# A change to a kernel

A Trainium2 kernel in raw Bass. Each change is traced through the code before it is run; then its result is given, and at the end why.

## The inputs

From the reference program:

~~~python
kernel_name = 'mk_gnn_resnorm_d4_gnn_r8_3999c7'
~~~

The reference program's inputs, by name, type and shape:

~~~text
x: float32 [6250, 96]
src: int32 [106250]
dst: int32 [106250]
edge_attr_17: float32 [106250, 17]
edge_attr_32: float32 [106250, 32]
L0_gnn_W1: float32 [96, 17]
L0_gnn_b1: float32 [96]
L0_gnn_W2: float32 [96, 96]
L0_gnn_b2: float32 [96]
L0_gnn_Ws: float32 [96, 96]
L0_gnn_bs: float32 [96]
L0_gnn_Wn: float32 [96, 96]
L0_gnn_bn: float32 [96]
L1_gnn_W1: float32 [96, 96]
L1_gnn_b1: float32 [96]
L1_gnn_W2: float32 [96, 96]
L1_gnn_b2: float32 [96]
L1_gnn_gn1_w: float32 [96]
L1_gnn_gn1_b: float32 [96]
L1_gnn_gn1_a: float32 [96]
L1_gnn_gn2_w: float32 [96]
L1_gnn_gn2_b: float32 [96]
L1_gnn_gn2_a: float32 [96]
L2_gnn_W1_msg: float32 [96, 96]
L2_gnn_W1_edge: float32 [32, 96]
L2_gnn_W1_root: float32 [96, 96]
L2_gnn_b1: float32 [96]
L2_gnn_W2_msg: float32 [96, 96]
L2_gnn_W2_edge: float32 [32, 96]
L2_gnn_W2_root: float32 [96, 96]
L2_gnn_b2: float32 [96]
L3_gnn_W_lin: float32 [96, 96]
L3_gnn_b_lin: float32 [96]
L3_gnn_W_root: float32 [96, 96]
L3_gnn_b_root: float32 [96]
~~~

## The kernel

This version passes the check below. Parts that the changes do not touch are left out, as marked.

~~~python
import concourse.bass as bass
from concourse import mybir
from contextlib import ExitStack
P = 128
D = 96
N = 6250
E = 106250
ED0, ED2 = 17, 32
EPS = 1e-5
TILE = 128
TPC = 4
CHUNK = TILE * TPC
SLOTS = 8
BUFS = 4
ROUNDS = SLOTS // BUFS
CPH = 2
HALVES = SLOTS // CPH
HALF = CHUNK * CPH
STEP = CHUNK * SLOTS
ITERS = -(-E // STEP)
EP = ITERS * STEP
GT = 5
GROUP = GT * P
PAIRS = -(-N // (2 * GROUP))
GROUPS = 2 * PAIRS
NP = GROUPS * GROUP
NT = GROUPS * GT
BLK = 256
# ... lines 29 to 34 stand in the diff
STACK2 = PARTS * ED2
FLAT0 = ED0 * STEP // P
FLAT2 = ED2 * STEP // P
AHEAD = 2
FILTER, SUM, MAX = "filter", "sum", "max"
PASSES = [FILTER, SUM, SUM, MAX, MAX, SUM]
(M_W2_0, M_WS_0, M_WN_0, M_W1_1, M_W2_1, M_MSG1, M_ROOT1, M_MSG2, M_ROOT2, M_LIN, M_ROOT3) = range(11)
MATS = 11
(C_B1_0, C_B2_0, C_B_1, C_B_2, C_W_1, C_W_2, C_G_1, C_G_2, C_A_1, C_A_2) = range(10)
NCOL = 10
BF16_MAX = 3.3895313892515355e38
def at_least(engine, semaphore, value):
    if isinstance(value, int) and value <= 0:
        return
    engine.wait_ge(semaphore, value)
def settle(engine, tally):
    engine.sem_inc(tally, 1)
def before(i, k, lag):
    return i - (lag > k), (k - lag) % SLOTS
def within(g):
    return not isinstance(g, int) or 0 <= g < GROUPS
def over_groups(engine, step):
    for g in range(2):
        step(g, 0, g)
    with engine.Fori(1, PAIRS - 1) as j:
        for h in range(2):
            step(2 * j + h, j, h)
    for g in range(GROUPS - 2, GROUPS + 2):
        step(g, g // 2, g % 2)
def earlier(j, h, lag):
    return (j - 1 if lag > h else j) if lag < 2 else j - 1, (h - lag) % 2
def build(nc, x, mats, cols, edge_w, part_of, eye, node_ids, src_idx, dst_shifted, blk_first, ea17, ea32, out):
    f32, bf16, i32 = mybir.dt.float32, mybir.dt.bfloat16, mybir.dt.int32
    ALU, ACT, AX = mybir.AluOpType, mybir.ActivationFunctionType, mybir.AxisListType
    with ExitStack() as ctx:
        def sb(name, shape, dt=f32):
            return ctx.enter_context(nc.sbuf_tensor(name, shape, dt))
        def sem(name):
            return ctx.enter_context(nc.semaphore(name))
# ... lines 74 to 82 left out
        x1 = dram("x1", (NP, D))
        h1 = dram("h1", (NP, D))
        x2 = dram("x2", (NP, D))
        t3 = dram("t3", (NP, D))
        c1 = dram("c1", (NP, D))
        t4 = dram("t4", (NP, D))
        x3 = dram("x3", (NP, D))
        t5 = dram("t5", (NP, D))
# ... lines 91 to 97 left out
        w_stack = sb("w_stack", [STACK0, D], bf16)
        eye_sb = sb("eye_sb", [P, P])
        ids_sb = sb("ids_sb", [P, SEARCHES + 1])
        eps_sb = sb("eps_sb", [P, 1])
        def mat(m):
# ... lines 103 to 119 stand in the diff
        cap_sb = sb("cap_sb", [P, COLS], bf16)
# ... lines 121 to 139 left out
        mask_dinv = sb("mask_dinv", [P, NT])
        idx = [sb(f"idx{h}", [P, CPH * TPC], i32) for h in range(HALVES)]
        flags = [sb(f"flags{h}", [D, HALF], bf16) for h in range(HALVES)]
        edge_in = [sb(f"edge_in{h}", [STACK0, HALF], bf16) for h in range(HALVES)]
# ... lines 144 to 146 left out
        hid = [sb(f"hid{b}", [D + 1, CHUNK]) for b in range(2)]
        msg = [sb(f"msg{b}", [P, TPC * D]) for b in range(2)]
# ... lines 149 to 158 stand in the diff
        u = sb("u", [P, GT, D])
        y = [sb(f"y{h}", [P, GT, D]) for h in range(2)]
# ... lines 161 to 168 stand in the diff
        gn_mv = sb("gn_mv", [D, 2])
# ... lines 170 to 172 left out
            return gn[:, c:c + 1]
        bank = [ctx.enter_context(nc.psum_tensor(f"bank{b}", [P, 512], f32)) for b in range(8)]
        ps_x = [bank[0], bank[1]]
        ps_back = [bank[2], bank[3]]
        ps_hid = [bank[4], bank[5]]
        ps_w = [bank[6], bank[7]]
        ps_t = [bank[0], bank[1]]
        ps_t2 = [bank[2], bank[3]]
# ... lines 181 to 186 stand in the diff
        s_dst_in = sem("s_dst_in")
# ... lines 188 to 208 left out
        s_w_part = sem("s_w_part")
# ... lines 210 to 215 stand in the diff
        s_gath = [sem(f"s_gath{k}") for k in range(SLOTS)]
        s_hid = sem("s_hid")
        s_relu = sem("s_relu")
        s_w = sem("s_w")
        s_msg = sem("s_msg")
        s_xt = sem("s_xt")
        s_scan = sem("s_scan")
        s_back = sem("s_back")
        s_evac = sem("s_evac")
# ... lines 225 to 252 stand in the diff
                    "conv": by_conv, "conv_ev": by_conv, "conv_bn": by_conv, "gn": GN_STEPS * (conv is not None),
                    "relu": GROUPS * finish,
                }
                self.start = {name: counts.get(name, 0) for name in adds}
                for name, n in adds.items():
# ... lines 258 to 280 stand in the diff
        @block.sync
        def _(sp):
            def edge_pass(q, kind):
# ... lines 284 to 313 left out
                def load_flags(i, h):
                    e0 = ((i - q * ITERS) * HALVES + h) * HALF
                    sp.dma_start(flags[h][:], flag_row[:, bass.ds(e0, HALF)].to_broadcast([D, HALF])).then_inc(s_flags[h], 16)
# ... lines 317 to 322 left out
                def load_idx_behind(i, h):
                    i, h = (i, h + 1) if h + 1 < HALVES else (i + 1, 0)
                    for k in range(h * CPH, (h + 1) * CPH):
# ... lines 326 to 348 stand in the diff
                    for b in range(AHEAD):
# ... lines 350 to 358 left out
                    sp.wait_ge(s_parts_out0, 16 * AHEAD)
# ... lines 360 to 364 left out
                    sp.dma_start(dst_f.rearrange("(p c) a -> p (c a)", p=P), dst_cur_f[:]).then_inc(s_flag_out, 16)
                    sp.wait_ge(s_flag_made, 3)
                    sp.dma_start(cap_row.rearrange("a (p c) -> (a p) c", p=P), cap_sb[:]).then_inc(s_flag_out, 16)
# ... lines 368 to 381 stand in the diff
                        settle(sp, s_tally_sp)
# ... lines 383 to 390 left out
                if q == 1:
                    store_parts2(ITERS - 1)
                    sp.wait_ge(s_parts_out2, 16 * ITERS)
            def counts_shifted():
# ... lines 395 to 399 left out
                sp.dma_start(cnt_prev[:].rearrange("p (g t) -> p g t", t=GT),
# ... lines 401 to 416 stand in the diff
                edge_pass(q, kind)
# ... lines 418 to 423 left out
        def _(pool):
# ... lines 425 to 450 left out
            def fetch(q, ph):
# ... lines 452 to 456 left out
                for g in range(GROUPS):
                    if g >= 2:
                        pool.wait_ge(step[taken], ph.after(taken, g - 1))
                    for t in range(GT):
                        pool.indirect_dma_start(agg[g % 2][:, t, :], None, scan_rows,
                                                bass.IndirectOffsetOnAxis(ap=end_i[:, g * GT + t:g * GT + t + 1], axis=0)
                                                ).then_inc(pair["fetched"][g % 2], 16)
            for q, kind in enumerate(PASSES):
                edge_pass(q, kind)
                fetch(q, PHASES[q][0])
                last = PHASES[q][-1]
                table = "tab_out" if last.table is not None else "new_out"
                for h in range(2):
                    pool.wait_ge(pair[table][h], 16 * last.after(table, PAIRS))
        @block.tensor
        def _(pe):
            def edge_pass(q, kind):
                def hidden(i, k):
                    n, h, b = i * SLOTS + k, k // CPH, k % 2
                    lo = (k % CPH) * CHUNK
                    pe.wait_ge(s_edge[h], 16 * PARTS * (i + 1))
                    at_least(pe, s_relu, n - 1)
                    nc.tensor.matmul(ps_hid[b][0:D, :], w_stack[:], edge_in[h][:, lo:lo + CHUNK],
                                     start=True, stop=True).then_inc(s_hid, 1)
                def filters(i, k):
                    n, b = i * SLOTS + k, k % 2
                    pe.wait_ge(s_relu, n + 1)
                    at_least(pe, s_msg, n - 1)
                    for j in range(TPC):
                        m = nc.tensor.matmul(ps_w[b][:, j * D:(j + 1) * D], hid[b][:, j::TPC], mat(M_W2_0), start=True, stop=True)
                    m.then_inc(s_w, 1)
# ... lines 488 to 509 left out
                def backward(i, k):
                    n, b = i * SLOTS + k, k % 2
                    pe.wait_ge(s_scan, n + 1)
                    at_least(pe, s_evac, n - 1)
# ... lines 514 to 531 stand in the diff
                with pe.Fori(first + 1, last + 1) as i:
# ... lines 533 to 538 stand in the diff
            def transpose_tiles(dst, src, semaphore):
                for b, (a, e) in enumerate(TCUT):
                    for t in range(a, e):
                        m = nc.tensor.transpose(dst[b][0:D, (t - a) * P:(t - a + 1) * P], src[:, t, :], eye_sb[:])
                m.then_inc(semaphore, 1)
            def conv_phase(ph):
                def one(g, j, h):
                    if within(g):
                        pe.wait_ge(step["masked"], ph.after("masked", g + 1))
                        at_least(pe, step["agg_ev"], ph.after("agg_ev", g))
                        transpose_tiles(ps_t, aggm[h], step["agg_tr"])
                    if within(g - 1):
                        _, b = earlier(j, h, 1)
                        pe.wait_ge(step["agg_ev"], ph.after("agg_ev", g))
                        at_least(pe, step["conv_ev"], ph.after("conv_ev", g - 1))
                        for c in range(2):
                            m = nc.tensor.matmul(ps_c[c][0:D, 0:GROUP // 2], mat(ph.conv[0])[0:D, :],
# ... lines 556 to 577 stand in the diff
                    if ph.tmat is not None and within(g - 2):
                        pe.wait_ge(step[ph.made], ph.after(ph.made, g - 1))
                        at_least(pe, step["new_ev"], ph.after("new_ev", g - 2))
                        transpose_tiles(ps_t2, new[h], step["new_tr"])
                    if ph.wn is not None and within(g):
                        pe.wait_ge(step["masked"], ph.after("masked", g + 1))
                        at_least(pe, step["agg_ev"], ph.after("agg_ev", g))
                        transpose_tiles(ps_t, aggm[h], step["agg_tr"])
                    if (ph.finish or ph.wn is not None) and within(g - 1):
                        at_least(pe, step[ph.opening], ph.after(ph.opening, g - 2))
# ... lines 588 to 594 stand in the diff
                                m = nc.tensor.matmul(ps_z[b][:, t * D:(t + 1) * D], agg_t[b][:, t * P:(t + 1) * P], mat(ph.wn),
# ... lines 596 to 604 left out
                if ph.finish or ph.wn is not None or ph.tmat is not None:
                    over_groups(pe, one)
            pe.wait_ge(s_const, 96)
# ... lines 608 to 615 stand in the diff
                        conv_phase(ph)
# ... lines 617 to 619 left out
        def _(act):
            def edge_pass(q, kind):
                def hidden(i, k):
                    n, b = i * SLOTS + k, k % 2
                    act.wait_ge(s_hid, n + 1)
                    at_least(act, s_w, n - 1)
                    nc.scalar.activation(hid[b][0:D, :], ps_hid[b][0:D, :], ACT.Relu, bias=col(C_B1_0)).then_inc(s_relu, 1)
                def backward(i, k):
                    n, b, m = i * SLOTS + k, k % 2, k % BUFS
                    act.wait_ge(s_back, n + 1)
                    at_least(act, s_rows_out[m], 16 * (i * ROUNDS + k // BUFS))
                    nc.scalar.activation(back[m][:], ps_back[b][:, 0:TPC * D], ACT.Copy).then_inc(s_evac, 1)
                    act.wait_ge(s_evac, n + 1)
# ... lines 633 to 645 stand in the diff
                    for k in range(SLOTS):
                        chunk(i, k, SLOTS)
                for k in range(SLOTS - lag, SLOTS):
                    backward(last, k)
            def evacuate(dst, banks, semaphore):
                for b, (a, e) in enumerate(TCUT):
                    m = nc.scalar.activation(dst[0:D, a * P:e * P], banks[b][0:D, 0:(e - a) * P], ACT.Copy)
                m.then_inc(semaphore, 1)
            def conv_phase(ph):
                def one(g, j, h):
                    if within(g):
# ... lines 657 to 661 left out
                        m.then_inc(step["agg_ev"], 1)
                    if within(g - 1):
                        act.wait_ge(step["conv"], ph.after("conv", g))
# ... lines 665 to 668 left out
                over_groups(act, one)
# ... lines 670 to 692 stand in the diff
                        at_least(act, step["z"], ph.after("z", g - 1))
                        evacuate(agg_t[h], ps_t, step["agg_ev"])
                    if ph.tmat is not None and within(g - 2):
                        act.wait_ge(step["new_tr"], ph.after("new_tr", g - 1))
# ... lines 697 to 713 stand in the diff
                        at_least(act, pair["tab_out"][h], 16 * ph.after("tab_out", j - 1))
                        if ph.tscale:
                            for t in range(GT):
                                m = nc.scalar.activation(tab[h][:, t, :], ps_tab[:, t * D:(t + 1) * D], ACT.Copy,
                                                         scale=dinv[:, bass.ds((g - 2) * GT + t, 1)])
# ... lines 719 to 721 left out
                over_groups(act, one)
# ... lines 723 to 730 stand in the diff
# ... lines 731 to 737 left out
        def _(dve):
            def make_flags():
                dve.wait_ge(s_dst_in, 48)
                nc.vector.tensor_tensor(keep_sb[:], dst_cur[:], dst_prev[:], ALU.is_equal).then_inc(s_flag_made, 1)
                nc.vector.tensor_copy(dst_cur_f[:], dst_cur[:]).then_inc(s_flag_made, 1)
                dve.wait_ge(s_flag_made, 2)
                nc.vector.tensor_scalar(cap_half[:], keep_sb[:], -0.5, BF16_MAX, ALU.add, ALU.mult).then_inc(s_flag_half, 1)
                dve.wait_ge(s_flag_half, 1)
# ... lines 746 to 753 stand in the diff
# ... lines 754 to 819 left out
            def edge_pass(q, kind):
                op0, op1 = (ALU.min, ALU.max) if kind == MAX else (ALU.mult, ALU.add)
                def filtered(i, k):
                    n, b = i * SLOTS + k, k % 2
                    dve.wait_ge(s_w, n + 1)
                    dve.wait_ge(s_gath[k], 16 * TPC * (i + 1))
                    at_least(dve, s_xt, n - 1)
                    nc.vector.tensor_tensor(msg[b][:], ps_w[b][:, 0:TPC * D], rows[k][:], ALU.mult).then_inc(s_msg, 1)
                def reduce(i, k):
                    n, h, b = i * SLOTS + k, k // CPH, k % 2
                    lo = (k % CPH) * CHUNK
                    dve.wait_ge(s_xt, n + 1)
                    dve.wait_ge(s_flags[h], 16 * (i + 1))
                    at_least(dve, s_back, n + 1 - BUFS)
                    at_least(dve, s_scan, n)
                    nc.vector.tensor_tensor_scan(out=scan[k % BUFS][:], data0=flags[h][:, lo:lo + CHUNK], data1=ps_x[b][0:D, :],
                                                 initial=scan[(k - 1) % BUFS][:, CHUNK - 1:CHUNK], op0=op0, op1=op1
# ... lines 837 to 845 stand in the diff
                def iteration(i, behind, more):
# ... lines 847 to 862 left out
                    if q == 0:
                        split_layer0(i + AHEAD, 0)
                iteration(first, 0, True)
# ... lines 866 to 871 stand in the diff
                at_least(dve, step["agg_tr"], ph.after("agg_tr", g - 1))
                nc.vector.tensor_tensor(aggm[h][:], agg[h][:],
                                        mask[:, bass.ds(g * GT, GT)].unsqueeze(2).to_broadcast([P, GT, D]),
                                        ALU.mult).then_inc(step["masked"], 1)
            def conv_phase(ph):
                def one(g, j, h):
                    if within(g):
                        masked(ph, g, j, h)
                    if within(g - 2):
                        dve.wait_ge(step["conv_ev"], ph.after("conv_ev", g - 1))
                        for c in range(2):
                            n0 = (g - 2) * GROUP + c * (GROUP // 2)
                            width = min(GROUP // 2, N - n0) if isinstance(g, int) else GROUP // 2
                            m = nc.vector.bn_stats(conv_stats[:, bass.ds(2 * (g - 2) + c, 1), :].rearrange("d a s -> d (a s)"),
                                                   conv[:, bass.ds(n0, width)])
                        m.then_inc(step["conv_bn"], 1)
# ... lines 888 to 904 left out
            def node_phase(ph):
                def chain(g, j, h):
# ... lines 907 to 910 left out
                    if ph.has_pre:
# ... lines 912 to 914 left out
                        else:
                            scale = mask if ph.scale is None else ph.scale
                            dve.wait_ge(pair["fetched"][h], 16 * GT * ph.after("fetched", j + 1))
# ... lines 918 to 922 left out
                        m.then_inc(step["pre"], 1)
                        dve.wait_ge(step["pre"], ph.after("pre", g + 1))
                        now = z[:]
# ... lines 926 to 956 stand in the diff
                    settle(dve, s_tally_dve)
                    for t in range(GT):
# ... lines 959 to 969 stand in the diff
                    if within(g - 1):
                        chain(g - 1, *earlier(j, h, 1))
# ... lines 972 to 974 left out
# ... lines 975 to 990 stand in the diff
# ... lines 991 to 1042 left out
~~~

## The check

Each version is built for the chip and then run in the instruction-level simulator with its race detector on. The run must end, and the outputs must be finite and agree with the reference within bounds. A version can fail by a data race, a semaphore race, a deadlock, NaN or inf, wrong values, a read of memory that it has not written, or a refusal by the build. The simulator fills memory that was never written with NaN and refuses most reads of bytes that still belong to an earlier tile.

## Change 1, to the kernel above

~~~diff
--- before.py
+++ after.py
@@ -29,6 +29,9 @@
 NBLK = EP // BLK
 SEARCHES = ROUNDS * ITERS
 assert SEARCHES >= NT
+ROOT_SLOTS = 2
+NT_ROOM = ROOT_SLOTS * ITERS
+assert NT_ROOM >= NT and SLOTS == 4 * ROOT_SLOTS
 COLS = EP // P
 PARTS = 3
 STACK0 = 6 * ED0
@@ -103,17 +106,21 @@
             return mats_sb[:, m * D:(m + 1) * D]
         def col(c):
             return cols_sb[:, c:c + 1]
-        node_room = sb("node_room", [P, NP])
-        conv = node_room[0:D, :]
-        root_all = node_room[:, 0:NT * D].rearrange("p (n d) -> p n d", d=D)
-        early_room = sb("early_room", [P, NT * D])
-        sum_all = early_room[:].rearrange("p (n d) -> p n d", d=D)
+        rows_a = sb("rows_a", [P, NT_ROOM, D])
+        room_b = sb("room_b", [P, NT_ROOM * D])
+        rows_b = room_b[:].rearrange("p (n d) -> p n d", d=D)
         lo = [COLS, 2 * COLS] + [2 * COLS + (b + 1) * FLAT0 for b in range(AHEAD + 1)]
-        dst_cur_f, cap_half = early_room[:, 0:lo[0]], early_room[:, lo[0]:lo[1]]
-        raw0 = [early_room[:, lo[1 + b]:lo[2 + b]] for b in range(AHEAD)]
-        rest0 = early_room[:, lo[1 + AHEAD]:lo[2 + AHEAD]]
-        raw2, rest2 = early_room[:, 0:FLAT2], early_room[:, FLAT2:2 * FLAT2]
-        assert max(lo[2 + AHEAD], 2 * FLAT2) <= NT * D
+        dst_cur_f, cap_half = room_b[:, 0:lo[0]], room_b[:, lo[0]:lo[1]]
+        raw0 = [room_b[:, lo[1 + b]:lo[2 + b]] for b in range(AHEAD)]
+        rest0 = room_b[:, lo[1 + AHEAD]:lo[2 + AHEAD]]
+        assert lo[2 + AHEAD] <= NT * D
+        room_c = sb("room_c", [P, NP])
+        root_all = room_c[:, 0:NT_ROOM * D].rearrange("p (n d) -> p n d", d=D)
+        conv = room_c[0:D, :]
+        raw2, rest2 = room_c[:, 0:FLAT2], room_c[:, FLAT2:2 * FLAT2]
+        assert NT_ROOM * D <= NP
+        root_in = sb("root_in", [P, D])
+        root_t = sb("root_t", [D + 1, P])
         dst_cur = sb("dst_cur", [P, COLS], i32)
         dst_prev = sb("dst_prev", [P, COLS], i32)
         keep_sb = sb("keep_sb", [P, COLS], bf16)
@@ -149,10 +156,8 @@
         scan = [sb(f"scan{k}", [D, CHUNK]) for k in range(BUFS)]
         back = [sb(f"back{k}", [P, TPC * D]) for k in range(BUFS)]
         agg = [sb(f"agg{h}", [P, GT, D]) for h in range(2)]
-        own = [sb(f"own{h}", [P, GT, D]) for h in range(2)]
-        res_all = sb("res_all", [P, NT, D])
         aggm = [sb(f"aggm{h}", [P, GT, D]) for h in range(2)]
-        own_t = [sb(f"own_t{h}", [D + 1, GROUP]) for h in range(2)]
+        relu_t = [sb(f"relu_t{h}", [D, GROUP]) for h in range(2)]
         agg_t = [sb(f"agg_t{h}", [D + 1, GROUP]) for h in range(2)]
         new_t = sb("new_t", [D + 1, GROUP])
         z = sb("z", [P, GT, D])
@@ -161,8 +166,8 @@
         stats = sb("stats", [P, GT, 6])
         mv = [sb(f"mv{h}", [P, GT, 2]) for h in range(2)]
         std = sb("std", [P, GT])
-        rstd = sb("rstd", [P, GT])
-        shift = sb("shift", [P, GT])
+        rstd_all = sb("rstd_all", [P, NT_ROOM])
+        shift_all = sb("shift_all", [P, NT_ROOM])
         new = [sb(f"new{h}", [P, GT, D]) for h in range(2)]
         tab = [sb(f"tab{h}", [P, GT, D]) for h in range(2)]
         conv_stats = sb("conv_stats", [D, 2 * GROUPS, 6])
@@ -181,6 +186,8 @@
         ps_z = [bank[4], bank[5]]
         ps_tab = bank[6]
         ps_c = [bank[6], bank[7]]
+        ps_root_t = bank[6][0:D, TPC * D:TPC * D + P]
+        ps_root = bank[7][:, TPC * D:TPC * D + D]
         TCUT = [(0, 4), (4, GT)]
         s_const = sem("s_const")
         s_ones = sem("s_ones")
@@ -210,6 +217,11 @@
         s_w_stack = sem("s_w_stack")
         s_res = sem("s_res")
         s_sum = sem("s_sum")
+        s_root_in = sem("s_root_in")
+        s_root_tr = sem("s_root_tr")
+        s_root_ev = sem("s_root_ev")
+        s_root = sem("s_root")
+        s_root_out = sem("s_root_out")
         s_idx = [sem(f"s_idx{h}") for h in range(HALVES)]
         s_flags = [sem(f"s_flags{h}") for h in range(HALVES)]
         s_edge = [sem(f"s_edge{h}") for h in range(HALVES)]
@@ -225,28 +237,28 @@
         s_rows_out = [sem(f"s_rows_out{k}") for k in range(BUFS)]
         s_tally_sp, s_tally_pool, s_tally_dve = (sem(f"s_tally_{e}") for e in ("sp", "pool", "dve"))
         GN_STEPS = 9
-        pair = {name: [sem(f"n_{name}{h}") for h in range(2)] for name in ("fetched", "own", "new_out", "tab_out")}
+        pair = {name: [sem(f"n_{name}{h}") for h in range(2)] for name in ("fetched", "new_out", "tab_out")}
         step = {name: sem("n_" + name) for name in (
-            "masked", "agg_tr", "agg_ev", "own_tr", "own_ev", "root", "root_ev", "z", "pre", "u", "y", "bn", "mv", "std",
+            "masked", "agg_tr", "agg_ev", "z", "pre", "u", "y", "bn", "mv", "std",
             "rstd", "shift", "new", "new_tr", "new_ev", "tab", "tab_ev", "conv", "conv_ev", "conv_bn", "gn", "relu")}
         counts = {}
         class NodePhase:
-            def __init__(self, root=None, conv=None, wn=None, finish=False, act=None, norm=False, out=None, table=None,
-                         tmat=None, tscale=False, rest=None, scale=None, chain=(None,), made=None):
-                self.root, self.conv, self.wn, self.finish, self.act, self.norm = root, conv, wn, finish, act, norm
+            def __init__(self, conv=None, wn=None, finish=False, act=None, norm=False, out=None, table=None,
+                         tmat=None, tscale=False, rest=None, keep=None, keep_step=None, scale=None, chain=(None,), made=None):
+                self.conv, self.wn, self.finish, self.act, self.norm = conv, wn, finish, act, norm
                 self.out, self.table, self.tmat, self.tscale, self.rest, self.scale = out, table, tmat, tscale, rest, scale
                 self.has_pre, self.has_u = "pre" in chain, "u" in chain
                 self.opening, self.closing = chain[0], chain[-1]
                 self.made = made
-                self.fetches = root is None and not finish
+                self.keep, self.keep_step = keep, keep_step
+                self.fetches = not finish
                 self.masks = conv is not None or wn is not None
-                by_root, by_conv, by_mask = GROUPS * (root is not None), GROUPS * (conv is not None), GROUPS * self.masks
+                by_conv, by_mask = GROUPS * (conv is not None), GROUPS * self.masks
                 by_norm, by_table, rows_made = GROUPS * norm, GROUPS * (tmat is not None), out is not None
                 adds = {
-                    "fetched": PAIRS * self.fetches, "own": PAIRS * (root is not None),
+                    "fetched": PAIRS * self.fetches,
                     "new_out": PAIRS * rows_made, "tab_out": PAIRS * (table is not None),
                     "masked": by_mask, "agg_tr": by_mask, "agg_ev": by_mask,
-                    "own_tr": by_root, "own_ev": by_root, "root": by_root, "root_ev": by_root,
                     "z": GROUPS * (finish or wn is not None), "pre": GROUPS * self.has_pre, "u": GROUPS * self.has_u,
                     "y": by_norm, "bn": by_norm, "mv": by_norm, "std": by_norm, "rstd": by_norm, "shift": by_norm,
                     "new": by_norm, "new_tr": by_table, "new_ev": by_table, "tab": by_table, "tab_ev": by_table,
@@ -258,23 +270,22 @@
                     counts[name] = self.start[name] + n
             def after(self, name, n):
                 return self.start[name] + n
-        r0 = NodePhase(root=(x, M_WS_0))
-        n0 = NodePhase(wn=M_WN_0, act="relu", norm=True, rest=res_all, out=x1, chain=("pre", "y"), made="new")
+        n0 = NodePhase(wn=M_WN_0, act="relu", norm=True, rest=rows_a, keep=rows_b, keep_step="new", out=x1,
+                       chain=("pre", "y"), made="new")
         n1 = NodePhase(conv=(M_W1_1, C_B_1, C_W_1, C_G_1, C_A_1))
-        f1 = NodePhase(finish=True, rest=res_all, out=h1, chain=("u",), made="u")
+        f1 = NodePhase(finish=True, rest=rows_a, keep=rows_a, keep_step="u", out=h1, chain=("u",), made="u")
         n2 = NodePhase(conv=(M_W2_1, C_B_2, C_W_2, C_G_2, C_A_2))
-        f2 = NodePhase(finish=True, norm=True, rest=sum_all, out=x2, table=t3, tmat=M_MSG1, chain=("y",), made="new")
-        r3 = NodePhase(root=(x2, M_ROOT1))
-        n3 = NodePhase(act="leaky", out=c1, table=t4, tmat=M_MSG2, chain=("pre", "u"), made="u")
-        r4 = NodePhase(root=(c1, M_ROOT2))
-        n4 = NodePhase(act="leaky", norm=True, rest=res_all, out=x3, table=t5, tmat=M_LIN, tscale=True,
+        f2 = NodePhase(finish=True, norm=True, rest=rows_a, keep=rows_b, keep_step="y", table=t3, tmat=M_MSG1,
+                       chain=("y",), made="new")
+        n3 = NodePhase(act="leaky", keep=rows_a, keep_step="u", table=t4, tmat=M_MSG2, chain=("pre", "u"), made="u")
+        n4 = NodePhase(act="leaky", norm=True, rest=rows_b, keep=rows_b, keep_step="y", table=t5, tmat=M_LIN, tscale=True,
                        chain=("pre", "u", "y"), made="new")
-        r5 = NodePhase(root=(x3, M_ROOT3))
-        n5 = NodePhase(act="relu", norm=True, rest=res_all, out=out, scale=mask_dinv, chain=("pre", "y"), made="new")
-        ROOTS = [r0, None, None, r3, r4, r5]
+        n5 = NodePhase(act="relu", norm=True, rest=rows_b, keep=rows_a, keep_step="new", out=out, scale=mask_dinv,
+                       chain=("pre", "y"), made="new")
         PHASES = [[n0], [n1, f1], [n2, f2], [n3], [n4], [n5]]
-        RESIDUALS = [(x, res_all), (x1, res_all), (h1, sum_all), (x2, res_all), None, (x3, res_all)]
-        residual_count = [sum(r is not None for r in RESIDUALS[:q + 1]) for q in range(len(PASSES))]
+        ROOTS = [(rows_a, M_WS_0, False), None, None, (rows_b, M_ROOT1, True), (rows_a, M_ROOT2, False), (rows_b, M_ROOT3, True)]
+        def root_start(q):
+            return NT_ROOM * sum(r is not None for r in ROOTS[:q])
         def group_rows(table, g):
             return table[bass.ds(g * GROUP, GROUP), :].rearrange("(p t) d -> p t d", p=P)
         block = ctx.enter_context(nc.Block())
@@ -326,23 +337,6 @@
                         at_least(sp, s_gath[k], 16 * TPC * i)
                     settle(sp, s_tally_sp)
                     load_idx(i, h)
-                def load_node_rows():
-                    if RESIDUALS[q] is not None:
-                        source, target = RESIDUALS[q]
-                        sp.dma_start(target[:].rearrange("p (g t) d -> p g (t d)", t=GT),
-                                     source.rearrange("(g p t) d -> p g (t d)", p=P, t=GT)).then_inc(s_res, 16)
-                    if ROOTS[q] is None:
-                        return
-                    ph, rows_dram = ROOTS[q], ROOTS[q].root[0]
-                    def load_group(g, h):
-                        sp.dma_start(own[h][:], group_rows(rows_dram, g)).then_inc(pair["own"][h], 16)
-                    def one(g, j, h):
-                        if within(g) and within(g + 2):
-                            sp.wait_ge(step["own_tr"], ph.after("own_tr", g + 1))
-                            load_group(g + 2, h)
-                    for h in range(2):
-                        load_group(h, h)
-                    over_groups(sp, one)
                 if q == 0:
                     for h in range(HALVES):
                         load_idx(0, h)
@@ -368,14 +362,14 @@
                     sp.wait_ge(s_flag_out, 48)
                     for h in range(HALVES):
                         load_flags(0, h)
-                    load_node_rows()
+                    sp.dma_start(rows_a[:, 0:NT, :].rearrange("p (g t) d -> p g (t d)", t=GT),
+                                 x.rearrange("(g p t) d -> p g (t d)", p=P, t=GT)).then_inc(s_res, 16)
                     load_idx_behind(0, HALVES - 1)
                 else:
                     for h in range(HALVES):
                         load_half(q * ITERS, h)
                     if q == 1:
                         load_raw2(0)
-                    load_node_rows()
                 with sp.Fori(q * ITERS + 1, (q + 1) * ITERS) as i:
                     if q == 0:
                         sp.wait_ge(s_parts_out0, 16 * i + 16)
@@ -401,16 +395,20 @@
                              cnt_row[0, 0:NP].rearrange("(g p t) -> p g t", p=P, t=GT)).then_inc(s_prev_in, 16)
             def node_phase(ph):
                 def one(g, j, h):
-                    if within(g - 1):
+                    if ph.out is not None and within(g - 1):
                         _, b = earlier(j, h, 1)
                         sp.wait_ge(step[ph.made], ph.after(ph.made, g))
-                        sp.dma_start(group_rows(ph.out, g - 1), new[b][:]).then_inc(pair["new_out"][b], 16)
+                        settle(sp, s_tally_sp)
+                        sp.dma_start(group_rows(ph.out, g - 1),
+                                     ph.keep[:, bass.ds((g - 1) * GT, GT), :].rearrange("p t d -> p (t d)")
+                                     ).then_inc(pair["new_out"][b], 16)
                     if ph.table is not None and within(g - 2):
                         sp.wait_ge(step["tab_ev"], ph.after("tab_ev", g - 1))
                         sp.dma_start(group_rows(ph.table, g - 2), tab[h][:]).then_inc(pair["tab_out"][h], 16)
                 over_groups(sp, one)
                 for h in range(2):
-                    sp.wait_ge(pair["new_out"][h], 16 * ph.after("new_out", PAIRS))
+                    if ph.out is not None:
+                        sp.wait_ge(pair["new_out"][h], 16 * ph.after("new_out", PAIRS))
                     if ph.table is not None:
                         sp.wait_ge(pair["tab_out"][h], 16 * ph.after("tab_out", PAIRS))
             for q, kind in enumerate(PASSES):
@@ -514,18 +512,32 @@
                     for j in range(TPC):
                         m = nc.tensor.transpose(ps_back[b][:, j * D:(j + 1) * D], scan[k % BUFS][:, j::TPC], eye_sb[0:D, 0:D])
                     m.then_inc(s_back, 1)
+                def root_step(i, k):
+                    m, at = k // 4, k % 4
+                    n = root_start(q) + ROOT_SLOTS * (i - q * ITERS) + m
+                    if at == 1:
+                        pe.wait_ge(s_root_in, n + 1)
+                        at_least(pe, s_root_ev, n)
+                        nc.tensor.transpose(ps_root_t, root_in[:], eye_sb[:]).then_inc(s_root_tr, 1)
+                    if at == 3:
+                        pe.wait_ge(s_root_ev, n + 1)
+                        at_least(pe, s_root_out, n)
+                        nc.tensor.matmul(ps_root, root_t[:], mat(ROOTS[q][1]), start=True, stop=True).then_inc(s_root, 1)
                 def chunk(i, k, behind):
                     if kind == FILTER:
                         hidden(i, k)
                         if behind >= 1:
-                            forward(*before(i, k, 1))
-                        filters(i, k)
+                            filters(*before(i, k, 1))
                         if behind >= 2:
-                            backward(*before(i, k, 2))
+                            forward(*before(i, k, 2))
+                        if behind >= 3:
+                            backward(*before(i, k, 3))
                     else:
                         forward(i, k)
                         if behind >= 1:
                             backward(*before(i, k, 1))
+                    if ROOTS[q] is not None:
+                        root_step(i, k)
                 first, last = q * ITERS, (q + 1) * ITERS - 1
                 for k in range(SLOTS):
                     chunk(first, k, k)
@@ -533,6 +545,9 @@
                     for k in range(SLOTS):
                         chunk(i, k, SLOTS)
                 if kind == FILTER:
+                    filters(last, SLOTS - 1)
+                    forward(last, SLOTS - 2)
+                    backward(last, SLOTS - 3)
                     forward(last, SLOTS - 1)
                     backward(last, SLOTS - 2)
                 backward(last, SLOTS - 1)
@@ -556,22 +571,6 @@
                                                  agg_t[b][0:D, c * GROUP // 2:(c + 1) * GROUP // 2], start=True, stop=True)
                         m.then_inc(step["conv"], 1)
                 over_groups(pe, one)
-            def root_phase(ph):
-                def one(g, j, h):
-                    if within(g):
-                        pe.wait_ge(pair["own"][h], 16 * ph.after("own", j + 1))
-                        at_least(pe, step["own_ev"], ph.after("own_ev", g))
-                        transpose_tiles(ps_t, own[h], step["own_tr"])
-                    if within(g - 1):
-                        _, b = earlier(j, h, 1)
-                        pe.wait_ge(step["own_ev"], ph.after("own_ev", g))
-                        at_least(pe, step["root_ev"], ph.after("root_ev", g - 2))
-                        for t in range(GT):
-                            m = nc.tensor.matmul(ps_z[b][:, t * D:(t + 1) * D], own_t[b][:, t * P:(t + 1) * P], mat(ph.root[1]),
-                                                 start=True, stop=True)
-                        m.then_inc(step["root"], 1)
-                over_groups(pe, one)
-                pe.wait_ge(step["root_ev"], ph.after("root_ev", GROUPS))
             def node_phase(ph):
                 def one(g, j, h):
                     _, b = earlier(j, h, 1)
@@ -588,7 +587,7 @@
                         if ph.finish:
                             pe.wait_ge(step["relu"], ph.after("relu", g))
                             for t in range(GT):
-                                m = nc.tensor.transpose(ps_z[b][:, t * D:(t + 1) * D], own_t[b][0:D, t::GT], eye_sb[0:D, 0:D])
+                                m = nc.tensor.transpose(ps_z[b][:, t * D:(t + 1) * D], relu_t[b][:, t::GT], eye_sb[0:D, 0:D])
                         else:
                             pe.wait_ge(step["agg_ev"], ph.after("agg_ev", g))
                             for t in range(GT):
@@ -608,8 +607,6 @@
             pe.wait_ge(s_ones, 1)
             pe.wait_ge(s_w_stack, PARTS)
             for q, kind in enumerate(PASSES):
-                if ROOTS[q] is not None:
-                    root_phase(ROOTS[q])
                 edge_pass(q, kind)
                 for ph in PHASES[q]:
                     if ph.conv is not None:
@@ -633,13 +630,38 @@
                     e0 = (i - q * ITERS) * STEP + k * CHUNK
                     act.dma_start(scan_rows[bass.ds(e0, CHUNK), :].rearrange("(p j) d -> p (j d)", p=P), back[m][:]
                                   ).then_inc(s_rows_out[m], 16)
-                lag = 2 if kind == FILTER else 1
+                def root_step(i, k):
+                    m, at = k // 4, k % 4
+                    rows_of, _, norm_due = ROOTS[q]
+                    tile = ROOT_SLOTS * (i - q * ITERS) + m
+                    n = root_start(q) + tile
+                    here = rows_of[:, bass.ds(tile, 1), :].rearrange("p a d -> p (a d)")
+                    if at == 0:
+                        if norm_due:
+                            scale, bias = rstd_all[:, bass.ds(tile, 1)], shift_all[:, bass.ds(tile, 1)]
+                            nc.scalar.activation(root_in[:], here, ACT.Identity, bias=bias, scale=scale).then_inc(s_root_in, 1)
+                            act.wait_ge(s_root_in, n + 1)
+                            nc.scalar.activation(here, here, ACT.Identity, bias=bias, scale=scale)
+                        else:
+                            nc.scalar.activation(root_in[:], here, ACT.Copy).then_inc(s_root_in, 1)
+                    if at == 2:
+                        act.wait_ge(s_root_tr, n + 1)
+                        nc.scalar.activation(root_t[0:D, :], ps_root_t, ACT.Copy).then_inc(s_root_ev, 1)
+                    if at == 3:
+                        act.wait_ge(s_root, n + 1)
+                        nc.scalar.activation(root_all[:, bass.ds(tile, 1), :].rearrange("p a d -> p (a d)"), ps_root, ACT.Copy
+                                             ).then_inc(s_root_out, 1)
+                lag = 3 if kind == FILTER else 1
                 def chunk(i, k, behind):
                     if kind == FILTER:
                         hidden(i, k)
                     if behind >= lag:
                         backward(*before(i, k, lag))
+                    if ROOTS[q] is not None:
+                        root_step(i, k)
                 first, last = q * ITERS, (q + 1) * ITERS - 1
+                if q == 0:
+                    act.wait_ge(s_res, 16)
                 for k in range(SLOTS):
                     chunk(first, k, k)
                 with act.Fori(first + 1, last + 1) as i:
@@ -670,23 +692,11 @@
                 act.wait_ge(step["gn"], ph.after("gn", 4))
                 nc.scalar.activation(gcol(G_STD), gcol(G_VAR), ACT.Sqrt, bias=eps_sb[0:D, :]).then_inc(step["gn"], 1)
                 act.wait_ge(step["gn"], ph.after("gn", GN_STEPS))
-            def root_phase(ph):
-                def one(g, j, h):
-                    if within(g):
-                        act.wait_ge(step["own_tr"], ph.after("own_tr", g + 1))
-                        at_least(act, step["root"], ph.after("root", g - 1))
-                        evacuate(own_t[h], ps_t, step["own_ev"])
-                    if within(g - 1):
-                        _, b = earlier(j, h, 1)
-                        act.wait_ge(step["root"], ph.after("root", g))
-                        nc.scalar.activation(root_all[:, bass.ds((g - 1) * GT, GT), :].rearrange("p t d -> p (t d)"),
-                                             ps_z[b][:, 0:GT * D], ACT.Copy).then_inc(step["root_ev"], 1)
-                over_groups(act, one)
             def node_phase(ph):
                 def one(g, j, h):
                     if ph.finish and within(g):
                         at_least(act, step["z"], ph.after("z", g - 1))
-                        nc.scalar.activation(own_t[h][0:D, :], conv[:, bass.ds(g * GROUP, GROUP)], ACT.Relu,
+                        nc.scalar.activation(relu_t[h][:], conv[:, bass.ds(g * GROUP, GROUP)], ACT.Relu,
                                              bias=gcol(G_SHIFT), scale=gcol(G_SCALE)).then_inc(step["relu"], 1)
                     if ph.wn is not None and within(g):
                         act.wait_ge(step["agg_tr"], ph.after("agg_tr", g + 1))
@@ -697,17 +707,18 @@
                         at_least(act, step["tab"], ph.after("tab", g - 2))
                         evacuate(new_t, ps_t2, step["new_ev"])
                     if ph.norm and within(g - 1):
-                        i, b = earlier(j, h, 1)
+                        _, b = earlier(j, h, 1)
                         act.wait_ge(step["mv"], ph.after("mv", g))
                         at_least(act, step["rstd"], ph.after("rstd", g - 1))
                         nc.scalar.activation(std[:], mv[b][:, :, 1], ACT.Sqrt, bias=eps_sb[:]).then_inc(step["std"], 1)
                         act.wait_ge(step["shift"], ph.after("shift", g))
-                        at_least(act, pair["new_out"][b], 16 * ph.after("new_out", i))
                         if ph.tmat is not None:
                             at_least(act, step["new_tr"], ph.after("new_tr", g - 2))
                         for t in range(GT):
-                            m = nc.scalar.activation(new[b][:, t, :], y[b][:, t, :], ACT.Identity,
-                                                     bias=shift[:, t:t + 1], scale=rstd[:, t:t + 1])
+                            n = bass.ds((g - 1) * GT + t, 1)
+                            target = ph.keep[:, n, :].rearrange("p a d -> p (a d)") if ph.keep_step == "new" else new[b][:, t, :]
+                            source = ph.keep[:, n, :].rearrange("p a d -> p (a d)") if ph.keep_step == "y" else y[b][:, t, :]
+                            m = nc.scalar.activation(target, source, ACT.Identity, bias=shift_all[:, n], scale=rstd_all[:, n])
                         m.then_inc(step["new"], 1)
                     if ph.tmat is not None and within(g - 2):
                         act.wait_ge(step["tab"], ph.after("tab", g - 1))
@@ -723,8 +734,6 @@
             act.wait_ge(s_const, 96)
             act.wait_ge(s_ones, 1)
             for q, kind in enumerate(PASSES):
-                if ROOTS[q] is not None:
-                    root_phase(ROOTS[q])
                 edge_pass(q, kind)
                 if q == 0:
                     act.wait_ge(s_deg1, 1)
@@ -746,8 +755,10 @@
                 nc.vector.tensor_scalar(cap_sb[:], cap_half[:], 2.0, None, ALU.mult).then_inc(s_flag_made, 1)
                 nc.vector.memset(zero_sb[:], 0.0)
                 nc.vector.memset(scan[BUFS - 1][:], 0.0)
+                for t in (rows_a[:, NT:NT_ROOM, :], rows_b[:, NT:NT_ROOM, :], rstd_all[:, NT:NT_ROOM], shift_all[:, NT:NT_ROOM]):
+                    nc.vector.memset(t, 0.0)
                 nc.vector.memset(eps_sb[:], EPS)
-                for t in (*own_t, *agg_t, new_t, *hid):
+                for t in (*agg_t, new_t, root_t, *hid):
                     m = nc.vector.memset(t[D:D + 1, :], 1.0)
                 m.then_inc(s_ones, 1)
                 nc.vector.tensor_copy(first_f[:], first_i[:]).then_inc(s_first_f, 1)
@@ -837,9 +848,10 @@
                                                  ).then_inc(s_scan, 1)
                 def chunk(i, k, behind):
                     if kind == FILTER:
-                        filtered(i, k)
                         if behind >= 1:
-                            reduce(*before(i, k, 1))
+                            filtered(*before(i, k, 1))
+                        if behind >= 2:
+                            reduce(*before(i, k, 2))
                     else:
                         reduce(i, k)
                 first, last = q * ITERS, (q + 1) * ITERS - 1
@@ -866,6 +878,8 @@
                 with dve.Fori(first + 1, last + 1) as i:
                     iteration(i, SLOTS, True)
                 if kind == FILTER:
+                    filtered(last, SLOTS - 1)
+                    reduce(last, SLOTS - 2)
                     reduce(last, SLOTS - 1)
             def masked(ph, g, j, h):
                 dve.wait_ge(pair["fetched"][h], 16 * GT * ph.after("fetched", j + 1))
@@ -926,31 +940,35 @@
                     if ph.has_u:
                         if ph.norm:
                             at_least(dve, step["y"], ph.after("y", g))
+                        target = u[:] if ph.norm else ph.keep[:, tiles, :]
+                        if ph.finish:
+                            nc.vector.tensor_tensor(target, now, ph.rest[:, tiles, :], ALU.add).then_inc(step["u"], 1)
                         else:
-                            at_least(dve, pair["new_out"][h], 16 * ph.after("new_out", j))
-                            if ph.tmat is not None:
+                            m = nc.vector.scalar_tensor_tensor(out=target, in0=now, scalar=0.01, in1=now,
+                                                               op0=ALU.mult, op1=ALU.max)
+                            if ph.tmat is not None and not ph.norm:
                                 at_least(dve, step["new_tr"], ph.after("new_tr", g - 1))
-                        target = u if ph.norm else new[h]
-                        if ph.finish:
-                            nc.vector.tensor_tensor(target[:], now, ph.rest[:, tiles, :], ALU.add).then_inc(step["u"], 1)
-                        else:
-                            nc.vector.scalar_tensor_tensor(out=target[:], in0=now, scalar=0.01, in1=now,
-                                                           op0=ALU.mult, op1=ALU.max).then_inc(step["u"], 1)
+                                m = nc.vector.scalar_tensor_tensor(out=new[h][:], in0=now, scalar=0.01, in1=now,
+                                                                   op0=ALU.mult, op1=ALU.max)
+                            m.then_inc(step["u"], 1)
                         dve.wait_ge(step["u"], ph.after("u", g + 1))
                         now = u[:]
                     if not ph.norm:
                         return
                     at_least(dve, step["new"], ph.after("new", g - 1))
+                    target = ph.keep[:, tiles, :] if ph.keep_step == "y" else y[h][:]
                     if ph.act == "relu":
-                        m = nc.vector.scalar_tensor_tensor(out=y[h][:], in0=now, scalar=0.0, in1=ph.rest[:, tiles, :],
+                        m = nc.vector.scalar_tensor_tensor(out=target, in0=now, scalar=0.0, in1=ph.rest[:, tiles, :],
                                                            op0=ALU.max, op1=ALU.add)
                     else:
-                        m = nc.vector.tensor_tensor(y[h][:], now, ph.rest[:, tiles, :], ALU.add)
+                        m = nc.vector.tensor_tensor(target, now, ph.rest[:, tiles, :], ALU.add)
                     m.then_inc(step["y"], 1)
                     dve.wait_ge(step["y"], ph.after("y", g + 1))
                     at_least(dve, step["mv"], ph.after("mv", g))
                     for t in range(GT):
-                        m = nc.vector.bn_stats(stats[:, t, :], y[h][:, t, :])
+                        source = (ph.keep[:, bass.ds(g * GT + t, 1), :].rearrange("p a d -> p (a d)") if ph.keep_step == "y"
+                                  else y[h][:, t, :])
+                        m = nc.vector.bn_stats(stats[:, t, :], source)
                     m.then_inc(step["bn"], 1)
                     at_least(dve, step["std"], ph.after("std", g - 1))
                     dve.wait_ge(step["bn"], ph.after("bn", g + 1))
@@ -959,11 +977,10 @@
                         m = nc.vector.bn_aggr(mv[h][:, t, :], stats[:, t, :])
                     m.then_inc(step["mv"], 1)
                     dve.wait_ge(step["std"], ph.after("std", g + 1))
-                    at_least(dve, step["new"], ph.after("new", g))
-                    nc.vector.reciprocal(rstd[:], std[:]).then_inc(step["rstd"], 1)
+                    nc.vector.reciprocal(rstd_all[:, tiles], std[:]).then_inc(step["rstd"], 1)
                     dve.wait_ge(step["rstd"], ph.after("rstd", g + 1))
-                    nc.vector.scalar_tensor_tensor(out=shift[:], in0=mv[h][:, :, 0], scalar=-1.0, in1=rstd[:],
-                                                   op0=ALU.mult, op1=ALU.mult).then_inc(step["shift"], 1)
+                    nc.vector.scalar_tensor_tensor(out=shift_all[:, tiles], in0=mv[h][:, :, 0], scalar=-1.0,
+                                                   in1=rstd_all[:, tiles], op0=ALU.mult, op1=ALU.mult).then_inc(step["shift"], 1)
                 def one(g, j, h):
                     if ph.masks and within(g):
                         masked(ph, g, j, h)
@@ -975,16 +992,18 @@
             make_flags()
             split_weights()
             for q, kind in enumerate(PASSES):
-                if RESIDUALS[q] is not None and RESIDUALS[q][1] is sum_all:
-                    dve.wait_ge(s_res, 16 * residual_count[q])
-                    nc.vector.tensor_tensor(sum_all[:], sum_all[:], res_all[:], ALU.add).then_inc(s_sum, 1)
+                if q == 2:
+                    for h in range(2):
+                        dve.wait_ge(pair["new_out"][h], 16 * f1.after("new_out", PAIRS))
+                    nc.vector.tensor_tensor(rows_a[:], rows_a[:], rows_b, ALU.add).then_inc(s_sum, 1)
                 edge_pass(q, kind)
                 if q == 0:
                     count_in_block(ITERS - 1, ROUNDS - 1)
                     make_ends()
-                dve.wait_ge(s_res, 16 * residual_count[q])
                 if q == 2:
                     dve.wait_ge(s_sum, 1)
+                if ROOTS[q] is not None:
+                    dve.wait_ge(s_root_out, root_start(q + 1))
                 for ph in PHASES[q]:
                     if ph.conv is not None:
                         conv_phase(ph)
~~~

### Trace

1. The diff, in order.
   - Constants: `ROOT_SLOTS = 2`, `NT_ROOM`.
   - Rooms: `rows_a`, `room_b`/`rows_b` (also raw0, rest0, dst_cur_f, cap_half), `room_c` (root_all, conv, raw2, rest2), `root_in`, `root_t`.
   - `own`, `res_all`, `own_t` go; `relu_t`, `rstd_all`, `shift_all` come.
   - PSUM: `ps_root_t` in bank 6 and `ps_root` in bank 7, columns from 384.
   - Semaphores: `s_root_in/tr/ev/root/out`; the own and root steps go.
   - NodePhase: `keep`, `keep_step`; new phase list; `RESIDUALS` removed.
   - SP: `load_node_rows` removed, one load of x; node stores read `ph.keep`.
   - PE: `root_step`, filter lags 1, 2, 3; `root_phase` removed. ACT: `root_step`, lag 3, `keep` targets.
   - DVE: memsets, filter lags, `keep` targets, whole-room sum at q == 2, wait on `s_root_out`.

2. Sizes. ITERS = 26, STEP = 4096, PAIRS = 5, GROUPS = 10, NP = 6400, NT = 50, so NT_ROOM = 52 ≥ 50 and SLOTS = 8 = 4·2. Bytes per partition removed: 25600 + 19200 + 3840 + 19200 + 5120 + 40 = 73000. Added: 19968 + 19968 + 25600 + 384 + 512 + 5120 + 416 = 71968. The total shrinks. `NT_ROOM * D` = 4992 ≤ 6400.

3. Room overlaps. COLS = 832 and FLAT0 = 544, so `lo` ends at 3296. The memset of `rows_b[:, NT:NT_ROOM, :]` covers columns 4800 to 4991, apart from raw0 and rest0. raw2 shares room_c with root_all: the load of q = 1 comes after SP's `new_out` waits of n0, whose chain has already read root_all. conv is written after edge pass 1, behind agg and masked from DVE. No overlap fault appears here.

4. Root pipeline, q = 0, i = 0. k = 0: ACT, past `act.wait_ge(s_res, 16)`, copies tile 0 to root_in, s_root_in = 1. k = 1: PE waits for 1 and transposes, s_root_tr = 1. k = 2: ACT evacuates, s_root_ev = 1. k = 3: PE matmuls, s_root = 1; ACT stores, s_root_out = 1. k = 4 is tile 1, and ACT rewrites root_in only after having waited for s_root_tr = 1. A middle trip i = 13 handles tiles 26 and 27; the last, i = 25, tiles 50 and 51, whose rows the memset zeroed before `s_ones`. The count ends at 52 = `root_start(1)`. Row D of root_t holds 1.0 from the memset list. No wait precedes its producer in this order, so no cycle is found.

5. Filter lags. PE at k issues hidden(k), filters(k-1), forward(k-2), backward(k-3); the tail issues filters(7), forward(6), backward(5), forward(7), backward(6), and backward(7). ACT uses lag 3 and finishes 5, 6, 7. DVE uses filtered(k-1), reduce(k-2), then filtered(7), reduce(6), reduce(7). Every chunk is handled once, and waits are on absolute n, so the lags agree.

6. PSUM sharing. At k = 1 PE runs filters(0) into bank 6 columns 0–383 and soon transposes into bank 6 columns 384–511, while DVE's filtered(0) reads bank 6. Does anything order those? `forward(*before(1, ...))` waits only for the message of the previous chunk 7, so filtered(0) can overlap the transpose. The bytes are disjoint. The Trainium skill says different engines on one bank and quadrant collide whatever the address, so this is an exposure. In the same way ACT's read of ps_root at k = 3 can meet filters(3) in bank 7. Whether the check's detector goes by bank rather than by bytes is not shown; this stays a possible failure B.

7. In-place normalization. For `norm_due`, ACT reads `here` into root_in, waits, then rewrites `here`. The later `s_root_out` comes from the same engine, whose queue the skill describes as strict FIFO, and DVE waits for the full count before node phases. Thus n4's `rest=rows_b` sees the normalized x2, with rstd_all and shift_all written by f2's chain.

8. Removed residual waits. n0 reads rows_a after DVE waits for `s_root_out` 52; ACT waited for s_res before any of it. That closes x for q = 0. At q = 2, DVE waits for f1's `new_out` on both parities before `rows_a += rows_b`, so f1's stores of rows_a have finished reading.

9. Residual contents, phase by phase. Before: `RESIDUALS[1] = (x1, res_all)`, so f1 with `rest=res_all` adds x1. `RESIDUALS[2]` loads h1 into sum_all and adds res_all, still x1, so f2 adds h1 + x1.
   After: the load puts x in rows_a. n0 has `rest=rows_a, keep=rows_b, keep_step="new"`: ACT writes x1 to rows_b. root_step of q = 0 has norm_due False and only reads rows_a. So when q = 1 begins, rows_a = x and rows_b = x1.

10. Is x1 moved to rows_a before f1? The removed `load_node_rows` was what fetched x1; the q == 1 branch of SP now only does load_half and load_raw2. No printed line writes rows_a between the x load and f1. f1 is `NodePhase(finish=True, rest=rows_a, keep=rows_a, keep_step="u", ...)`, and its chain computes `now + ph.rest[:, tiles, :]`. For group 0, tiles 0–4, this is relu(conv) + x, where the passing version gives relu(conv) + x1. Groups 5 and 9 do likewise. x is the raw input and x1 the normalized relu(...) + x, so the difference is not rounding. h1 is stored wrong, gathered in pass 2, and enters f2 through rows_a + rows_b = h1 + x1. The question ends as a fault.

11. The later phases. f2 keeps y in rows_b from rows_a. n3 keeps c1 in rows_a, which q = 4 reads as its root. n4 reads and rewrites the same rows_b tiles in one element-aligned instruction. n5 rests on rows_b and keeps into rows_a. These match the old x2, c1 and x3 roles; only f1 differs.

12. Weighing. f1's residual is wrong on every schedule and finite, and reaches the output through all later layers. The shared banks 6 and 7 could be reported earlier if the detector counts whole banks, but their bytes never overlap. The forecast is finite but wrong values.

Verdict before the run: it gives wrong values (chance of passing: 5 in 100).

### Result

The version failed with a data race.

~~~text
PsumBankConflict: PSUM bank conflict (core 0): DVE READ(bank6) and the earlier PE WRITE(bank6) both use PSUM bank 6, partitions 0-31, and nothing orders them: the earlier instruction is PE instruction #7 and engine DVE is only synchronized with PE instructions through #6.
Prior Instruction I-3879 :  PE Matmult wait:S[s_root_in]>=1 out=[dt.float32@bank6_set+384:[[512, 96], [1, 128]]] in=[dt.float32@eye_sb_set:[[128, 128], [1, 128]], dt.float32@root_in_set:[[96, 128], [1, 96]]] start_tensor_calc=True stop_tensor_calc=True is_transpose=True tile_size=(128, 128) tile_position=(0, 0)  update:S[s_root_tr]++1
Current Instruction I-9048 : DVE TensorTensor wait:S[s_gath0]>=64 out=[dt.float32@msg0_set:[[384, 128], [1, 384]]] in=[dt.float32@bank6_set:[[512, 128], [1, 384]], dt.float32@rows0_set:[[384, 128], [1, 384]]] op=AluOpType.mult  update:S[s_msg]++1
~~~

## Trying a fix

Step 6 found it: PE instruction #7 is the `s_root_in` transpose at column 384 of bank 6; `filtered(0)` is ordered only through #6, `filters(0)`. Its bank 7 exposure needs the same cure, and step 10's wrong `f1` residual is mended too.

~~~diff
--- before.py
+++ after.py
@@ -274,5 +274,5 @@
                        chain=("pre", "y"), made="new")
         n1 = NodePhase(conv=(M_W1_1, C_B_1, C_W_1, C_G_1, C_A_1))
-        f1 = NodePhase(finish=True, rest=rows_a, keep=rows_a, keep_step="u", out=h1, chain=("u",), made="u")
+        f1 = NodePhase(finish=True, rest=rows_b, keep=rows_a, keep_step="u", out=h1, chain=("u",), made="u")
         n2 = NodePhase(conv=(M_W2_1, C_B_2, C_W_2, C_G_2, C_A_2))
         f2 = NodePhase(finish=True, norm=True, rest=rows_a, keep=rows_b, keep_step="y", table=t3, tmat=M_MSG1,
@@ -481,4 +481,7 @@
                     pe.wait_ge(s_relu, n + 1)
                     at_least(pe, s_msg, n - 1)
+                    if k % 4 >= 2:
+                        pe.wait_ge(s_root_ev if k % 4 == 2 else s_root_out,
+                                   root_start(q) + ROOT_SLOTS * (i - q * ITERS) + k // 4 + 1)
                     for j in range(TPC):
                         m = nc.tensor.matmul(ps_w[b][:, j * D:(j + 1) * D], hid[b][:, j::TPC], mat(M_W2_0), start=True, stop=True)
@@ -516,5 +519,5 @@
                     m, at = k // 4, k % 4
                     n = root_start(q) + ROOT_SLOTS * (i - q * ITERS) + m
-                    if at == 1:
+                    if at == 2:
                         pe.wait_ge(s_root_in, n + 1)
                         at_least(pe, s_root_ev, n)
~~~

At slot 2 `forward(0)` has likely waited for `filtered(0)`, so bank 6 is idle; `filters(2)` then waits for `s_root_ev`. Bank 7 is likewise idle at slot 3, and `filters(3)` waits for `s_root_out`. Slots 6 and 7 and the tail follow the same counts. ACT raises each count one slot earlier, so no cycle appears. `f1` now adds x1. Left-out waits and later phases remain the risk, since the run stopped early. Chance of passing: 77 in 100.

The patched version passed the check.

The run confirms the patch in the simulator (it was not run on a chip): it cures the fault, keeping both root outputs in place. The move to `at == 2` answers the reported pair. The waits in `filters` order ACT's reads of `ps_root_t` and `ps_root` before the next writes to banks 6 and 7; no run reported those pairs. Given up is some freedom: `filters` of chunks 2, 3, 6 and 7 now waits for ACT's reads. That `forward(0)` waits for `filtered(0)` rests on left-out lines, as the forecast's "likely" says. The `f1` line rode along, and no run tested it alone.

## Why change 1 failed

The rule that the message applies goes by bank and 32-partition quadrant, not by address. Before the change, `root_phase` ran ahead of `edge_pass`, in `ps_t` and `ps_z`, and ended by waiting for `root_ev`.

A chip would be harmed when the accesses overlap: the Trainium skill's PSUM page reports, as measured, that a TensorE write against a VectorE read at disjoint columns raises an error, and that colliding reads mostly return wrong data.

The trace in hindsight. Step 6 found the exact pair, then called it only "a possible failure B" because "Whether the check's detector goes by bank rather than by bytes is not shown". Step 12 therefore ranked wrong values first. It granted that the shared banks "could be reported earlier" but did not follow that through: the pair stands in pass 0, while `f1` runs after edge pass 1 and values are compared only once the run ends.

Step 6 also supports itself with a wait of `forward` at k = 1. In the first trip `behind` is 1 there, so `chunk` issues no forward at all; only later trips issue one there, for chunk 7.

The second fault, in step 10, is real by the code, but no run showed it: the failing run stopped before `f1`, and the patched version already has `rest=rows_b`.

To carry over. When a change makes two engines access the same PSUM bank, whether they read or write, look for waits that order the accesses wherever they share a 32-partition quadrant; disjoint columns do not make them safe.
